# A change to a kernel

A Trainium2 kernel in raw Bass. Each change is traced through the code before it is run; then its result is given, and at the end why.

## The inputs

From the reference program:

~~~python
kernel_name = 'mk_gnn_resnorm_d1_gnn_r8_10d2af'
~~~

The reference program's inputs, by name, type and shape:

~~~text
x: float32 [6250, 256]
src: int32 [206250]
dst: int32 [206250]
edge_attr_16: float32 [206250, 16]
edge_attr_4: float32 [206250, 4]
L0_gnn_W_up0: float32 [64, 64]
L0_gnn_W_up1: float32 [64, 64]
L0_gnn_M1: float32 [16, 64]
L0_gnn_M2: float32 [64, 64]
L0_gnn_M3: float32 [64, 64]
L0_gnn_M4: float32 [64, 256]
L0_gnn_W_lin0: float32 [64, 64]
L0_gnn_W_lin1: float32 [64, 64]
L0_gnn_Wsc0: float32 [64, 64]
L0_gnn_Wsc1: float32 [64, 64]
L0_gnn_Wc0: float32 [64, 5]
L0_gnn_Wc1: float32 [64, 4]
L0_gnn_WB0: float32 [64, 64]
L0_gnn_WB1: float32 [64, 64]
L0_gnn_gamma0: float32 [64]
L0_gnn_beta0: float32 [64]
L0_gnn_gamma1: float32 [64]
~~~

## The kernel

This version passes the check below. Parts that the changes do not touch are left out, as marked.

~~~python
from contextlib import ExitStack
import concourse.bass as bass
from concourse import mybir
P = 128
C = 64
COMP = 4
F = COMP * C
R = 16
N = 6250
E = 206250
G = 4
U = 4
W = 32
SETCOLS = G // 2 * P
PAIRCOLS = 2 * SETCOLS
# ... lines 16 to 21 stand in the diff
CH = 200
CHUNKS = HALF // CH
UPT = 5
XRING = 4
OUTRING = 3
UPCHUNKS = NODES // (UPT * P)
NTILES = HALF // P
RING = 5
# ... lines 30 to 36 stand in the diff
f32 = mybir.dt.float32
f32r = mybir.dt.float32r
i32 = mybir.dt.int32
u32 = mybir.dt.uint32
ALU = mybir.AluOpType
ACT = mybir.ActivationFunctionType
# ... lines 43 to 54 stand in the diff
     (2, 3, 0), (3, 3, 1), (2, 2, 2), (3, 2, 3)),
)
STARTS = SCHEDULE[0][:4]
STOPS = SCHEDULE[1][-4:]
def build(nc, x_pairs, x_sets, src, dst, sh, rbf, w, out):
    up_table = nc.dram_tensor("up_table", (NODES, F), f32, kind="Internal").ap()
    with ExitStack() as whole:
        def sb(name, shape, dt=f32, ctx=whole):
            return ctx.enter_context(nc.sbuf_tensor(name, shape, dt))
        def sem(name):
            return whole.enter_context(nc.semaphore(name))
        wts = sb("wts", [P, 11, P])
        m1d = sb("m1d", [2 * R, P])
        m4 = sb("m4", [P, F])
        wc0 = sb("wc0", [P, 5])
        wc1 = sb("wc1", [P, 4])
        gamma0 = sb("gamma0", [P, 1])
        beta0 = sb("beta0", [P, 1])
        gamma1 = sb("gamma1", [P, 1])
        ident = sb("ident", [P, P])
        pair = sb("pair", [P, P])
        eps = sb("eps", [P, 1])
        fold = sb("fold", [P, W])
        acc = sb("acc", [P, 2, ACCW])
        x_all = sb("x_all", [P, COMP, HALF])
        with ExitStack() as edges:
            src_all = sb("src_all", [P, TILES], u32, edges)
            rel = sb("rel", [P, TILES], f32, edges)
            sh_all = sb("sh_all", [P, TILES, COMP], f32, edges)
            start_row = sb("start_row", [1, GROUPS], i32, edges)
            passes = sb("passes", [1, 1], i32, edges)
            columns = sb("columns", [P, W], f32, edges)
            rbf_first = sb("rbf_first", [2 * R, 2, PAIRCOLS], f32, edges)
            sh_loaded = sem("sh_loaded")
            prepare(nc, w, x_pairs, src, dst, sh, rbf, rbf_first, wts, m1d, m4, wc0, wc1, gamma0, beta0, gamma1, ident, pair,
                    fold, eps, acc, up_table, src_all, rel, sh_all, start_row, passes, columns, sh_loaded, sem)
            edge_phase(nc, edges, rbf, rbf_first, x_sets, x_all, up_table, m1d, m4, wts, fold, acc, src_all, rel, sh_all,
                       start_row, passes, columns, sh_loaded, sem)
        with ExitStack() as nodes:
            node_phase(nc, nodes, x_all, wts, wc0, wc1, gamma0, beta0, gamma1, ident, pair, eps, acc, out, sem)
def prepare(nc, w, x_pairs, src, dst, sh, rbf, rbf_first, wts, m1d, m4, wc0, wc1, gamma0, beta0, gamma1, ident, pair, fold, eps,
            acc, up_table, src_all, rel, sh_all, start_row, passes, columns, sh_loaded, sem):
# ... lines 97 to 107 left out
    moved = sem("up_moved")
# ... lines 109 to 112 left out
    blocks = GROUPS // TBLOCK
    lo, hi = slice(0, C), slice(C, 2 * C)
    LOWEST, SPREAD, HIGHEST = 2, 4, 8
    with ExitStack() as ctx:
        def sb(name, shape, dt=f32):
            return ctx.enter_context(nc.sbuf_tensor(name, shape, dt))
        xin = sb("xin", [P, XRING, 2, UPT * P])
        up_out = sb("up_out", [P, OUTRING, UPT, F])
        dst_i = sb("dst_i", [P, TILES], i32)
        iota_i = sb("iota_i", [P, W], i32)
        low = sb("low", [P, GROUPS])
        low_t = sb("low_t", [TBLOCK, blocks])
        low_b = sb("low_b", [TBLOCK, blocks, P])
        start = sb("start", [P, GROUPS])
# ... lines 127 to 129 left out
        up_ps = ctx.enter_context(nc.psum_tensor("up_ps", [P, 2, UPT + 1, F], f32))
        window_ps = ctx.enter_context(nc.psum_tensor("window_ps", [P, 2, 512], f32))
        rows = up_table.rearrange("(p n) f -> p n f", p=P)
        block = ctx.enter_context(nc.Block())
        @block.sync
        def _(sp):
            def load(c):
                if c >= XRING:
                    sp.wait_ge(product, c - XRING + 1)
                sp.dma_start(xin[:, c % XRING], x_pairs[:, c]).then_inc(x_loaded[c % XRING], 16)
            sp.wait_ge(up_cleared, 1)
            for tile, a, b in ((UP_A, "W_up0", "W_up1"), (UP_B, "W_up1", "W_up1")):
                sp.dma_start(wts[lo, tile, lo], w[a]).then_inc(up_weights, 16)
                sp.dma_start(wts[hi, tile, hi], w[b]).then_inc(up_weights, 16)
            load(0)
            sp.dma_start(dst_i[:, :], dst).then_inc(dst_loaded, 16)
            for c in range(1, UPCHUNKS):
                load(c)
            sp.dma_start(src_all[:, :], src).then_inc(src_loaded, 16)
            for g in range(2):
                sp.dma_start(rbf_first[:, g, :], rbf[g]).then_inc(src_loaded, 16)
            sp.wait_ge(src_loaded, 48)
        @block.tensor
        def _(pe):
            def multiply(c):
                pe.wait_ge(x_loaded[c % XRING], c // XRING * 16 + 16)
                if c >= 2:
                    pe.wait_ge(moved, c - 1)
                for t in range(UPT):
                    nc.tensor.matmul(up_ps[:, c % 2, t, 0:P], xin[:, c % XRING, 0, t * P:(t + 1) * P],
                                     wts[:, UP_A, :], start=True, stop=True)
                    last = nc.tensor.matmul(up_ps[:, c % 2, t, P:2 * P], xin[:, c % XRING, 1, t * P:(t + 1) * P],
                                            wts[:, UP_B, :], start=True, stop=True)
                last.then_inc(product, 1)
# ... lines 164 to 168 left out
            for k in range(blocks):
                last = nc.tensor.transpose(window_ps[0:TBLOCK, 0, k * P:(k + 1) * P],
                                           low[:, k * TBLOCK:(k + 1) * TBLOCK], ident[:, :])
            last.then_inc(transposed, 1)
# ... lines 173 to 175 left out
            for k in range(blocks):
                last = nc.tensor.matmul(window_ps[:, 1, k * TBLOCK:(k + 1) * TBLOCK], low_b[:, k, :],
                                        ident[0:TBLOCK, 0:TBLOCK], start=True, stop=True)
            last.then_inc(transposed, 1)
            for c in range(4, UPCHUNKS):
# ... lines 181 to 184 left out
        def _(act):
            for c in range(UPCHUNKS):
# ... lines 187 to 189 left out
                nc.scalar.activation(up_out[:, c % OUTRING], up_ps[:, c % 2, 0:UPT, :], ACT.Identity).then_inc(moved, 1)
                act.wait_ge(moved, c + 1)
                act.dma_start(rows[:, c * UPT:(c + 1) * UPT, :], up_out[:, c % OUTRING]).then_inc(stored[c % OUTRING], 16)
            act.dma_start(sh_all[:, :, :], sh).then_inc(sh_loaded, 16)
            for b in range(OUTRING):
                act.wait_ge(stored[b], 16 * -(-(UPCHUNKS - b) // OUTRING))
        @block.gpsimd
        def _(pool):
            nc.gpsimd.iota(iota_i[:, :], pattern=[[1, W]], base=0, channel_multiplier=0).then_inc(iota_made, 1)
            nc.gpsimd.memset(ident[:, :], 0.0).then_inc(zeroed, 1)
            nc.gpsimd.memset(pair[:, :], 0.0).then_inc(zeroed, 1)
# ... lines 201 to 209 left out
            for r in range(2):
                put(m1d[r * R:(r + 1) * R, r * C:(r + 1) * C], w["M1"])
            for tile, name in ((M2D, "M2"), (M3D, "M3"), (WB0D, "WB0"), (WB1D, "WB1"), (SC0D, "Wsc0"),
                               (SC1D, "Wsc1")):
                put(wts[lo, tile, lo], w[name])
                put(wts[hi, tile, hi], w[name])
            put(wts[lo, LIN0_LO, lo], w["W_lin0"])
            put(wts[lo, LIN1_LO, lo], w["W_lin1"])
            put(wts[hi, LIN1_HI, lo], w["W_lin1"])
# ... lines 219 to 223 left out
            for n, shift in enumerate((0, C, -C)):
                nc.gpsimd.affine_select(out=pair[:, :], in_=pair[:, :], compare_op=ALU.not_equal, fill=1.0,
                                        base=shift, pattern=[[-1, P]], channel_multiplier=1).then_inc(made, 1)
                pool.wait_ge(made, n + 2)
            for n in range(P // W):
                nc.gpsimd.affine_select(out=fold[:, :], in_=fold[:, :], compare_op=ALU.not_equal, fill=1.0,
                                        base=-W * n, pattern=[[-1, W]], channel_multiplier=1).then_inc(made, 1)
                pool.wait_ge(made, n + 5)
        @block.vector
        def _(dve):
            count = [0]
            def step(ins):
                count[0] += 1
                ins.then_inc(done, 1)
                dve.wait_ge(done, count[0])
            nc.vector.memset(wts[:, UP_A:UP_B + 1, :], 0.0).then_inc(up_cleared, 1)
            nc.vector.memset(wts[:, UP_B + 1:, :], 0.0).then_inc(cleared, 1)
            nc.vector.memset(m1d[:, :], 0.0).then_inc(cleared, 1)
# ... lines 242 to 246 left out
            step(nc.vector.tensor_reduce(low[:, :], rel[:, :].rearrange("p (g t) -> p g t", t=G), X, ALU.min))
            assert count[0] == LOWEST
            dve.wait_ge(transposed, 1)
            step(nc.vector.tensor_reduce(low_t[:, :],
                                         window_ps[0:TBLOCK, 0, :].rearrange("g (k p) -> g k p", p=P), X, ALU.min))
            step(nc.vector.tensor_copy(low_b[:, :, :], low_t[:, :].unsqueeze(2).broadcast_to([TBLOCK, blocks, P])))
            assert count[0] == SPREAD
            nc.vector.memset(acc[:, :, :], 0.0)
            dve.wait_ge(transposed, 2)
            step(nc.vector.tensor_copy(start[:, :], window_ps[:, 1, 0:GROUPS]))
            step(nc.vector.tensor_copy(start_row[:, :], start[0:1, :]))
            rel3 = rel[:, :].rearrange("p (g t) -> p g t", t=G)
            step(nc.vector.tensor_tensor(rel3, rel3, start[:, :].unsqueeze(2).broadcast_to([P, GROUPS, G]),
                                         ALU.subtract))
            step(nc.vector.tensor_reduce(high[:, :], rel[:, :], X, ALU.max))
            assert count[0] == HIGHEST
            dve.wait_ge(weights, 16 * 29)
            nc.vector.tensor_scalar(m4[:, 3 * C:4 * C], m4[:, 3 * C:4 * C], 3.0 ** -0.5, None,
                                    ALU.mult).then_inc(scaled, 1)
            dve.wait_ge(transposed, 3)
            step(nc.vector.tensor_reduce(high_1[:, :], window_ps[0:1, 0, 0:P], X, ALU.max))
            step(nc.vector.tensor_copy(high_i[:, 0:1], high_1[:, :]))
# ... lines 269 to 279 stand in the diff
    xg = sb("xg", [P, U, G, F])
# ... lines 281 to 291 stand in the diff
    gathered = [sem(f"gathered{b}") for b in range(U)]
    idx_staged = sem("idx_staged")
    gather_gate = sem("gather_gate")
    tile_gate = sem("tile_gate")
    x_all_loaded = sem("x_all_loaded")
    mlp_product = sem("mlp_product")
    mlp_active = sem("mlp_active")
    radial_ready = sem("radial_ready")
    columns_made = sem("columns_made")
    onehot_made = sem("onehot_made")
    shot_made = sem("shot_made")
    prod_ready = sem("prod_ready")
    summed = sem("summed")
    moved = sem("moved")
    folded = sem("folded")
    added = sem("added")
    per_pass = [*rbf_loaded, x_all_loaded, idx_staged, gather_gate, tile_gate, mlp_product, mlp_active, radial_ready, columns_made,
                onehot_made, shot_made, prod_ready, summed, moved, folded, added]
    n_passes = nc.values_load(passes[0:1, 0:1], min_val=1, max_val=N // W + 1)
    with nc.Fori(0, n_passes) as k:
        earlier = k * (16 * G * (GROUPS // U))
# ... lines 313 to 415 stand in the diff
                    nc.vector.tensor_tensor(
# ... lines 417 to 428 stand in the diff
                        o[:, :, 0:5:4, :], rad[:, :, 0:2 * C].rearrange("p t (s c) -> p t s c", c=C),
                        rows[:, :, 0:C].unsqueeze(2).broadcast_to([P, G, 2, C]), ALU.mult)
                    nc.vector.tensor_tensor(
                        o[:, :, 1:4, :], rad[:, :, 2 * C:3 * C].unsqueeze(2).broadcast_to([P, G, 3, C]),
                        vector_rows, ALU.mult)
# ... lines 434 to 504 stand in the diff
                            else:
                                o = o.rearrange("n (s c) -> n s c", c=C)[:, 0:harmonic + 1:harmonic, :]
                                terms = terms[:, 4 + harmonic:3:-harmonic, :]
                            last = nc.tensor.matmul(o, shot[:, b, tile, harmonic, :], terms,
# ... lines 509 to 554 stand in the diff
            @block.vector
            def _(dve):
                nc.vector.tensor_scalar(rel[:, :], rel[:, :], float(-W), None, ALU.add)
                nc.vector.tensor_scalar(start_row[:, :], start_row[:, :], float(W), float(N), ALU.add, ALU.min)
def node_phase(nc, ctx, x_all, wts, wc0, wc1, gamma0, beta0, gamma1, ident, pair, eps, acc, out, sem):
    def sb(name, shape, dt=f32):
        return ctx.enter_context(nc.sbuf_tensor(name, shape, dt))
    o_all = sb("o_all", [P, COMP, HALF])
    sums = sb("sums", [P, 2, CHUNKS])
    tot = sb("tot", [P, 4])
    stat = sb("stat", [P, 12])
    dense_phase(nc, wts, wc0, wc1, x_all, o_all, sums, acc, sem)
    norm_scales(nc, gamma0, beta0, gamma1, pair, eps, o_all, sums, tot, stat, sem)
    finish(nc, x_all, o_all, stat, ident, eps, out, sem)
def dense_phase(nc, wts, wc0, wc1, x_all, o_all, sums, acc, sem):
    a_ready = sem("a_ready")
    squares = sem("squares")
    lines = sem("lines")
    poly = sem("poly")
# ... lines 574 to 576 left out
    with ExitStack() as ctx:
        def sb(name, shape):
            return ctx.enter_context(nc.sbuf_tensor(name, shape, f32))
        sq = sb("sq", [P, 2, COMP, CH])
        line = sb("line", [P, 2, 2, CH])
        vv = sb("vv", [P, 2, CH])
        q = sb("q", [P, 2, 2, CH])
        basis = sb("basis", [P, 2, COMP, CH])
        junk = sb("junk", [P, 2, 3, CH])
        a_ps = ctx.enter_context(nc.psum_tensor("a_ps", [P, 2, COMP, 256], f32))
        o_ps = ctx.enter_context(nc.psum_tensor("o_ps", [P, 2, COMP, 256], f32))
        block = ctx.enter_context(nc.Block())
        @block.tensor
        def _(pe):
            def linear(i, b):
                j = i * 2 + b
                if not first(j, 2):
                    pe.wait_ge(b_ready, j - 1)
                for k in range(COMP):
                    wide = (LIN0_LO, LIN1_HI, LIN1_LO, LIN1_HI)[k]
                    for s in range(2):
                        node = j * CH + s * HALF
                        last = nc.tensor.matmul(a_ps[s * C:(s + 1) * C, b, k, 0:CH], wts[:, wide, 0:C],
                                                acc[:, k // 2, node:node + CH], start=True, stop=True)
                last.then_inc(a_ready, 1)
            def outputs(i, b):
                j = i * 2 + b
                if not first(j, 2):
                    pe.wait_ge(o_moved, j - 1)
                pe.wait_ge(b_ready, j + 1)
                for k in range(COMP):
                    nc.tensor.matmul(o_ps[:, b, k, 0:CH], wts[:, SC1D if k else SC0D, :],
                                     x_all[:, k, bass.ds(j * CH, CH)], start=True, stop=False)
                    last = nc.tensor.matmul(o_ps[:, b, k, 0:CH], wts[:, WB1D if k else WB0D, :],
                                            basis[:, b, k, :], start=False, stop=True)
                last.then_inc(o_ready, 1)
            for b in range(2):
                linear(0, b)
            for i in range(CHUNKS // 2):
                for b in range(2):
                    if i < CHUNKS // 2 - 1:
# ... lines 618 to 620 left out
        def _(act):
            def read(i, b):
                j = i * 2 + b
                act.wait_ge(a_ready, j + 1)
                if not first(j, 2):
                    act.wait_ge(b_ready, j - 1)
                nc.scalar.activation(sq[:, b], a_ps[:, b, :, 0:CH], ACT.Square).then_inc(squares, 1)
                for n, wc in enumerate((wc0, wc1)):
                    last = nc.scalar.activation(line[:, b, n, :], a_ps[:, b, 0, 0:CH], ACT.Identity,
                                                bias=wc[:, 0:1], scale=wc[:, 1:2])
                last.then_inc(lines, 1)
            def move(i, b):
                j = i * 2 + b
                act.wait_ge(o_ready, j + 1)
                nc.scalar.activation(o_all[:, 0, bass.ds(j * CH, CH)], o_ps[:, b, 0, 0:CH], ACT.Identity,
                                     accum_out=sums[:, 0, bass.ds(j, 1)])
                nc.scalar.activation(o_all[:, 1:COMP, bass.ds(j * CH, CH)], o_ps[:, b, 1:COMP, 0:CH], ACT.Identity)
                if not first(j, 2):
                    act.wait_ge(o_moved, j - 1)
                nc.scalar.activation(junk[:, b], o_ps[:, b, 1:COMP, 0:CH], ACT.Square,
                                     accum_out=sums[:, 1, bass.ds(j, 1)]).then_inc(o_moved, 1)
            def step(i):
                for b in range(2):
                    read(i, b)
                    move(i - 1, b)
# ... lines 646 to 648 left out
            with act.Fori(2, CHUNKS // 2) as i:
                step(i)
            for b in range(2):
                move(CHUNKS // 2 - 1, b)
        @block.vector
        def _(dve):
            def step(i, b):
                j = i * 2 + b
                dve.wait_ge(squares, j + 1)
                nc.vector.tensor_tensor(vv[:, b], sq[:, b, 1], sq[:, b, 2], ALU.add).then_inc(poly, 1)
                dve.wait_ge(lines, j + 1)
                nc.vector.scalar_tensor_tensor(q[:, b, 0], sq[:, b, 0], wc0[:, 3:4], line[:, b, 0], ALU.mult, ALU.add)
                dve.wait_ge(poly, j * 5 + 1)
                nc.vector.tensor_tensor(vv[:, b], vv[:, b], sq[:, b, 3], ALU.add)
                nc.vector.scalar_tensor_tensor(q[:, b, 1], sq[:, b, 0], wc1[:, 2:3], line[:, b, 1], ALU.mult, ALU.add)\
                  .then_inc(poly, 1)
                dve.wait_ge(poly, j * 5 + 2)
                nc.vector.scalar_tensor_tensor(q[:, b, 0], vv[:, b], wc0[:, 4:5], q[:, b, 0], ALU.mult, ALU.add)\
                  .then_inc(poly, 1)
                nc.vector.scalar_tensor_tensor(q[:, b, 1], vv[:, b], wc1[:, 3:4], q[:, b, 1], ALU.mult, ALU.add)\
                  .then_inc(poly, 1)
                dve.wait_ge(poly, j * 5 + 3)
                nc.vector.tensor_tensor(q[:, b, 0], a_ps[:, b, 0, 0:CH], q[:, b, 0], ALU.mult).then_inc(poly, 1)
                dve.wait_ge(poly, j * 5 + 4)
                if not first(j, 2):
                    dve.wait_ge(o_ready, j - 1)
                nc.vector.tensor_tensor(basis[:, b, 1:COMP, :], a_ps[:, b, 1:COMP, 0:CH],
                                        q[:, b, 1].unsqueeze(1).broadcast_to([P, 3, CH]), ALU.mult)
                dve.wait_ge(poly, j * 5 + 5)
                nc.vector.scalar_tensor_tensor(basis[:, b, 0, :], vv[:, b], wc0[:, 2:3], q[:, b, 0], ALU.mult, ALU.add)\
                  .then_inc(b_ready, 1)
# ... lines 680 to 685 left out
def norm_scales(nc, gamma0, beta0, gamma1, pair, eps, o_all, sums, tot, stat, sem):
# ... lines 687 to 689 left out
    with ExitStack() as ctx:
# ... lines 691 to 695 left out
        def _(dve):
            count = [0]
            def step(ins):
                count[0] += 1
                ins.then_inc(dve_step, 1)
                dve.wait_ge(dve_step, count[0])
# ... lines 702 to 715 left out
        def _(pe):
            pe.wait_ge(dve_step, 2)
            nc.tensor.matmul(ps[:, 0:2], pair[:, :], part[:, 0:2], start=True, stop=True).then_inc(pe_step, 1)
            pe.wait_ge(act_step, 2)
            pe.wait_ge(dve_step, 4)
            nc.tensor.matmul(ps[:, 2:3], pair[:, :], part[:, 2:3], start=True, stop=True).then_inc(pe_step, 1)
# ... lines 722 to 730 left out
def finish(nc, x_all, o_all, stat, ident, eps, out, sem):
# ... lines 732 to 744 left out
    with ExitStack() as ctx:
        y = ctx.enter_context(nc.sbuf_tensor("y", [P, RING, COMP, P], f32))
        st = ctx.enter_context(nc.sbuf_tensor("st", [P, RING, 2, 6], f32))
        mv = ctx.enter_context(nc.sbuf_tensor("mv", [P, RING, 2, 2], f32))
# ... lines 749 to 751 left out
        res = ctx.enter_context(nc.sbuf_tensor("res", [P, RING, 2, F], f32))
        y_ps = ctx.enter_context(nc.psum_tensor("y_ps", [P, RING, 2, F], f32))
        block = ctx.enter_context(nc.Block())
        @block.vector
        def _(dve):
            def vectors(i, b):
# ... lines 758 to 761 left out
                nc.vector.scalar_tensor_tensor(y[:, b, 1:COMP, :], o_all[:, 1:COMP, cols],
                                               stat[:, SCALE1:SCALE1 + 1], x_all[:, 1:COMP, cols],
                                               ALU.mult, ALU.add).then_inc(y1_made, 1)
            def statistics(i, b):
                dve.wait_ge(y_turned, i * RING + b + 1)
                for s in range(2):
                    last = nc.vector.bn_stats(st[:, b, s, :], y_ps[:, b, s, :])
                last.then_inc(ln_stats, 1)
            def moments(i, b):
                dve.wait_ge(ln_stats, i * RING + b + 1)
                dve.sem_inc(ln_gate, 1)
                for s in range(2):
                    last = nc.vector.bn_aggr(mv[:, b, s, :], st[:, b, s, :])
                last.then_inc(ln_moments, 1)
# ... lines 776 to 782 left out
            def step(i, b, ahead=True):
                statistics(i, b)
                if not first(i * RING + b):
                    inverses(*step_at(i, b, -1, RING))
                if ahead:
                    vectors(*step_at(i, b, 2, RING))
                if not first(i * RING + b):
                    shifts(*step_at(i, b, -1, RING))
                moments(i, b)
# ... lines 792 to 803 left out
        def _(pool):
            def scalars(i, b):
                g = i * RING + b
                pool.wait_ge(y0_scaled, g + 1)
                nc.gpsimd.tensor_tensor(y[:, b, 0, :], y[:, b, 0, :], x_all[:, 0, bass.ds(g * P, P)],
                                        ALU.add).then_inc(y0_made, 1)
# ... lines 810 to 815 left out
        def _(act):
# ... lines 817 to 826 left out
            def results(i, b):
# ... lines 828 to 831 left out
                for s in range(2):
                    last = nc.scalar.activation(res[:, b, s, :], y_ps[:, b, s, :], ACT.Identity,
                                                bias=shift[:, b, s:s + 1], scale=rstd[:, b, s:s + 1])
                last.then_inc(res_made, 1)
            def step(i, b, ahead=True):
                if ahead:
                    scale(*step_at(i, b, 3, RING))
                square_root(i, b)
                if not first(i * RING + b):
                    results(*step_at(i, b, -1, RING))
# ... lines 842 to 852 left out
        def _(pe):
            def step(i, b):
                g = i * RING + b
                pe.wait_ge(y0_made, g + 1)
                pe.wait_ge(y1_made, g + 1)
                if not first(g, RING):
                    pe.wait_ge(res_made, g - RING + 1)
                vector = y_ps[:, b, :, C:F].rearrange("p s (c k) -> p k s c", k=3)
                for k in range(COMP):
                    last = nc.tensor.transpose(vector[:, k - 1] if k else y_ps[:, b, :, 0:C], y[:, b, k, :],
                                               ident[:, :])
                last.then_inc(y_turned, 1)
# ... lines 865 to 870 left out
        def _(sp):
            def store(i, b, rows=(P, P)):
                g = i * RING + b
                sp.wait_ge(res_made, g + 1)
# ... lines 875 to 884 left out
            for b in range(RING):
                sp.wait_ge(stored[b], 32 * last_i + (32 if last_i * RING + b <= LAST_FULL else 16))
# ... lines 887 to 920 left out
~~~

## The check

Each version is built for the chip and then run in the instruction-level simulator with its race detector on. The run must end, and the outputs must be finite and agree with the reference within bounds. A version can fail by a data race, a semaphore race, a deadlock, NaN or inf, wrong values, a read of memory that it has not written, or a refusal by the build. The simulator fills memory that was never written with NaN and refuses most reads of bytes that still belong to an earlier tile. The race detector takes semaphore waits and drains, with what follows from them, as order. Queue order serves between TensorE's matmuls and transposes, except in the row-tile case below; on another engine it does not order a compute instruction's write after an earlier compute instruction's read, whatever the distance. It also counts as data races, when nothing orders them, two engines on one PSUM bank and 32-partition quadrant, reads included; two matmuls from different row tiles of one tiling mode into one bank and quadrant; and two Pool instructions in which different Q7 cores both read or both write the same 16 partitions, the cores being counted from each operand's start partition. A wait on an engine's compute instruction covers its earlier compute instructions. Most reads of SBUF or PSUM bytes last written under another tensor's name are refused, padding included.

## Change 1, to the kernel above

~~~diff
--- before.py
+++ after.py
@@ -16,6 +16,8 @@
 GROUPS = -(-E // (U * G * P)) * U
 USED = -(-E // (G * P))
 LAST_I = GROUPS // U - 1
+PAIRS = GROUPS // 2
+AHEAD = 6
 TILES = GROUPS * G
 HALF = -(-N // (2 * P)) * P
 NODES = 2 * HALF
@@ -30,7 +32,7 @@
 ACCW = NODES + W
 EPS = 1e-5
 TBLOCK = 101
-assert USED - LAST_I * U == 3 and HALF % CH == 0 and NTILES % RING == 0 and CHUNKS % 2 == 0 and UPCHUNKS % 2 == 0 and GROUPS % TBLOCK == 0
+assert USED - LAST_I * U == 3 and U == 4 and HALF % CH == 0 and NTILES % RING == 0 and CHUNKS % 2 == 0 and UPCHUNKS % 2 == 0 and GROUPS % TBLOCK == 0
 LAST_FULL = (N - HALF) // P
 LAST_ROWS = N - HALF - LAST_FULL * P
 UP_A, UP_B, M2D, M3D, WB0D, WB1D, SC0D, SC1D, LIN0_LO, LIN1_LO, LIN1_HI = range(11)
@@ -43,12 +45,8 @@
 X = mybir.AxisListType.X
 def first(step, count=1):
     return isinstance(step, int) and step < count
-def following(i, b, count=1):
-    return (i, b + count) if b + count < U else (i + 1, b + count - U)
 def step_at(i, b, d, unroll):
     return i + (b + d) // unroll, (b + d) % unroll
-def preceding(i, b, count=1):
-    return (i, b - count) if b >= count else (i - 1, b - count + U)
 SCHEDULE = (
     ((0, 0, 0), (1, 0, 1), (0, 1, 2), (1, 1, 3), (0, 2, 2), (1, 2, 3), (0, 3, 2), (1, 3, 3)),
     ((2, 0, 0), (3, 0, 1), (2, 1, 2), (3, 1, 3),
@@ -269,11 +267,25 @@
             step(nc.vector.tensor_scalar(high_i[:, 1:2], high_i[:, 0:1], W.bit_length() - 1, None,
                                          ALU.arith_shift_right))
             step(nc.vector.tensor_scalar(passes[:, :], high_i[:, 1:2], 1.0, None, ALU.add))
+FIRST_LAYERS = ((0, 0), (1, 0), (2, 0), (0, 1), (1, 1), (0, 2))
+assert len(FIRST_LAYERS) == AHEAD
+def to_come(w, count):
+    return not isinstance(w, int) or w + count < PAIRS
+def exists(pair, r):
+    return not isinstance(pair, int) or pair * 2 + r < USED
+def run(engine, wave):
+    for w in range(4):
+        wave(*divmod(w, 2))
+    with engine.Fori(2, LAST_I - 1) as i:
+        for q in range(2):
+            wave(i, q)
+    for w in range(PAIRS - 4, PAIRS + 2):
+        wave(*divmod(w, 2))
 def edge_phase(nc, ctx, rbf, rbf_first, x_sets, x_all, up_table, m1d, m4, wts, fold, acc, src_all, rel, sh_all, start_row,
                passes, columns, sh_loaded, sem):
     def sb(name, shape, dt=f32):
         return ctx.enter_context(nc.sbuf_tensor(name, shape, dt))
-    idx = sb("idx", [P, U, G], u32)
+    idx = sb("idx", [P, 2, 2 * G], u32)
     rbf_t = sb("rbf_t", [2 * R, 2, PAIRCOLS])
     hid = sb("hid", [P, 2, PAIRCOLS])
     r3 = sb("r3", [P, 2, PAIRCOLS])
@@ -281,11 +293,11 @@
     prod = sb("prod", [P, 2, G, 8, C])
     shot = sb("shot", [P, U, G, COMP, W])
     quarters = sb("quarters", [P, 2, F])
-    mlp_ps = ctx.enter_context(nc.psum_tensor("mlp_ps", [P, PAIRCOLS], f32))
+    mlp_ps = ctx.enter_context(nc.psum_tensor("mlp_ps", [P, 2, PAIRCOLS], f32))
     radial_ps = ctx.enter_context(nc.psum_tensor("radial_ps", [P, 2, G, F], f32))
-    sum_ps = ctx.enter_context(nc.psum_tensor("sum_ps", [P, 512], f32))
+    sum_ps = ctx.enter_context(nc.psum_tensor("sum_ps", [P, 2, F], f32))
     shared_ps = ctx.enter_context(nc.psum_tensor("shared_ps", [P, 512], f32))
-    folded_ps = shared_ps[:, 0:2 * W].rearrange("p (h w) -> p h w", h=2)
+    folded_ps = shared_ps[:, 0:4 * W].rearrange("p (r h w) -> p r h w", r=2, h=2)
     onehot_ps = shared_ps[:, P:P + G * W].rearrange("p (t w) -> p t w", t=G)
     columns_ps = shared_ps[:, 2 * P:2 * P + W]
     rbf_loaded = [sem(f"rbf_loaded{q}") for q in range(2)]
@@ -313,103 +325,95 @@
         with nc.Block() as block:
             @block.sync
             def _(sp):
-                def load(i, q):
-                    if not first(i, 2):
-                        sp.wait_ge(mlp_product, (i - 1) * 6 + q * 3 + 1)
-                    sp.dma_start(rbf_t[:, q, :], rbf[bass.ds(i * 2 + q, 1), :, :].rearrange("a r c -> r (a c)"))\
-                      .then_inc(rbf_loaded[q], 16)
-                for q in range(2):
-                    load(1, q)
+                def load(p, ring):
+                    if not first(p, 4):
+                        sp.wait_ge(mlp_product, p * 3 - 6)
+                    sp.dma_start(rbf_t[:, ring, :], rbf[bass.ds(p, 1), :, :].rearrange("a r c -> r (a c)"))\
+                      .then_inc(rbf_loaded[ring], 16)
+                def loads(i):
+                    for q in range(2):
+                        load(i * 2 + q, q)
+                loads(1)
                 cuts = [2 + (LAST_I - 1) * k // (COMP + 1) for k in range(COMP + 2)]
                 with sp.Fori(cuts[0], cuts[1]) as i:
-                    for q in range(2):
-                        load(i, q)
+                    loads(i)
                 for k in range(COMP):
                     sp.dma_start(x_all[:, k, :], x_sets[:, k, :]).then_inc(x_all_loaded, 16)
                     with sp.Fori(cuts[k + 1], cuts[k + 2]) as i:
-                        for q in range(2):
-                            load(i, q)
+                        loads(i)
                 sp.wait_ge(x_all_loaded, 16 * COMP)
             @block.scalar
             def _(act):
-                def stage(i, b):
-                    nc.scalar.copy(idx[:, b, :], src_all[:, bass.ds((i * U + b) * G, G)]).then_inc(idx_staged, 1)
-                def restage(i, b):
-                    act.wait_ge(gathered[b], earlier + (i + 1) * (16 * G))
-                    stage(i + 1, b)
-                def hidden(i, q, layer):
-                    act.wait_ge(mlp_product, i * 6 + q * 3 + layer + 1)
-                    o = hid[:, layer] if layer < 2 else r3[:, q]
-                    nc.scalar.activation(o, mlp_ps[:, :], ACT.Silu).then_inc(mlp_active, 1)
-                def move(i, b):
-                    g = i * U + b
+                def stage(p, ring):
+                    nc.scalar.copy(idx[:, ring, :], src_all[:, bass.ds(p * (2 * G), 2 * G)]).then_inc(idx_staged, 1)
+                def hidden(n, bank, layer, pair=None, ring=None):
+                    act.wait_ge(mlp_product, n + 1)
+                    if layer == 2 and not first(pair, 2):
+                        act.wait_ge(radial_ready, pair * 2 - 2)
+                    o = hid[:, layer] if layer < 2 else r3[:, ring]
+                    nc.scalar.activation(o, mlp_ps[:, bank, :], ACT.Silu).then_inc(mlp_active, 1)
+                def move(g, ring):
                     act.wait_ge(summed, g + 1)
                     if not first(g, 2):
                         act.wait_ge(folded, g - 1)
-                    nc.scalar.activation(quarters[:, b % 2, :], sum_ps[:, 0:F], ACT.Identity)\
-                      .then_inc(moved, 1)
-                def step(i, q, to_hide=True, to_stage=True):
-                    g = i * U + 2 * q
-                    ahead = (i, 1) if q == 0 else (i + 1, 0)
-                    if to_hide:
-                        hidden(*ahead, 0)
-                    if not first(g) and (to_stage or q == 0):
-                        back_i, back_b = preceding(i, 2 * q)
-                        if not (isinstance(back_i, int) and (back_i + 1) * U + back_b >= USED):
-                            restage(back_i, back_b)
-                    if to_hide:
-                        hidden(*ahead, 1)
-                    if not first(g):
-                        move(*preceding(i, 2 * q))
-                    if to_hide:
-                        hidden(*ahead, 2)
-                    if to_stage:
-                        restage(i, 2 * q)
-                    move(i, 2 * q)
-                for b in range(U):
-                    stage(0, b)
-                for layer in range(3):
-                    hidden(0, 0, layer)
-                for q in range(2):
-                    step(0, q)
-                with act.Fori(1, LAST_I) as i:
-                    for q in range(2):
-                        step(i, q)
-                step(LAST_I, 0, to_stage=False)
-                step(LAST_I, 1, to_hide=False, to_stage=False)
+                    nc.scalar.activation(quarters[:, ring, :], sum_ps[:, ring, :], ACT.Identity).then_inc(moved, 1)
+                def wave(i, q):
+                    w = i * 2 + q
+                    n = w * 3 + AHEAD
+                    if not first(w, 2):
+                        for r in range(2):
+                            if exists(w - 2, r):
+                                move((w - 2) * 2 + r, r)
+                    if to_come(w, 1):
+                        hidden(n, 3 * q % 2, 2, w + 1, (q + 1) % 2)
+                    if to_come(w, 2):
+                        hidden(n + 1, (3 * q + 1) % 2, 1)
+                    if not first(w) and to_come(w, 1):
+                        for r in range(2):
+                            act.wait_ge(gathered[(2 * q - 2 + r) % U],
+                                        earlier + ((i + 1) if q else i) * (16 * G))
+                        stage(w + 1, (q + 1) % 2)
+                    if to_come(w, 3):
+                        hidden(n + 2, 3 * q % 2, 0)
+                for p in range(2):
+                    stage(p, p)
+                for n, (layer, pair) in enumerate(FIRST_LAYERS):
+                    hidden(n, n % 2, layer, pair, pair % 2)
+                run(act, wave)
             @block.gpsimd
             def _(pool):
-                def gather(b):
-                    for t in range(G):
-                        nc.gpsimd.indirect_dma_start(
-                            out=xg[:, b, t, :], out_offset=None, in_=up_table[:, :],
-                            in_offset=bass.IndirectOffsetOnAxis(ap=idx[:, b, t:t + 1], axis=0))\
-                          .then_inc(gathered[b], 16)
-                def regather(i, b):
-                    pool.wait_ge(prod_ready, i * U + b - U + 1)
-                    pool.wait_ge(idx_staged, i * U + b + 1)
+                def gather(p, q):
+                    if not first(p, 2):
+                        pool.wait_ge(prod_ready, p * 2 - 2)
+                    if not first(p, 2):
+                        pool.wait_ge(summed, p * 2 - 2)
+                    pool.wait_ge(idx_staged, p + 1)
                     pool.sem_inc(gather_gate, 1)
-                    gather(b)
-                for b in range(U):
-                    pool.wait_ge(idx_staged, b + 1)
-                    gather(b)
+                    for r in range(2):
+                        if exists(p, r):
+                            for t in range(G):
+                                nc.gpsimd.indirect_dma_start(
+                                    out=xg[:, 2 * q + r, t, :], out_offset=None, in_=up_table[:, :],
+                                    in_offset=bass.IndirectOffsetOnAxis(
+                                        ap=idx[:, q, r * G + t:r * G + t + 1], axis=0))\
+                                  .then_inc(gathered[2 * q + r], 16)
+                for q in range(2):
+                    gather(q, q)
                 with pool.Fori(1, LAST_I) as i:
-                    for b in range(U):
-                        regather(i, b)
-                for b in range(USED - LAST_I * U):
-                    regather(LAST_I, b)
+                    for q in range(2):
+                        gather(i * 2 + q, q)
+                for q in range(2):
+                    gather(LAST_I * 2 + q, q)
             @block.vector
             def _(dve):
-                def onehots(i, b):
-                    g = i * U + b
+                def onehots(g):
                     if not first(g):
                         dve.wait_ge(shot_made, g)
                     nc.vector.tensor_tensor(
                         onehot_ps, columns_ps.unsqueeze(1).broadcast_to([P, G, W]),
                         rel[:, bass.ds(g * G, G)].unsqueeze(2).broadcast_to([P, G, W]), ALU.is_equal)\
                       .then_inc(onehot_made, 1)
-                def harmonics(i, b):
-                    g = i * U + b
+                def harmonics(g, b):
                     dve.wait_ge(onehot_made, g + 1)
                     if not first(g, U):
                         dve.wait_ge(summed, g - U + 1)
@@ -417,12 +421,11 @@
                         shot[:, b, :, :, :], onehot_ps.unsqueeze(2).broadcast_to([P, G, COMP, W]),
                         sh_all[:, bass.ds(g * G, G), :].unsqueeze(3).broadcast_to([P, G, COMP, W]), ALU.mult)\
                       .then_inc(shot_made, 1)
-                def products(i, b):
-                    g = i * U + b
+                def products(g, b, round):
                     if not first(g, 2):
                         dve.wait_ge(summed, g - 1)
                     dve.wait_ge(radial_ready, g + 1)
-                    dve.wait_ge(gathered[b], earlier + (i + 1) * (16 * G))
+                    dve.wait_ge(gathered[b], earlier + round * (16 * G))
                     rad, rows, o = radial_ps[:, b % 2], xg[:, b], prod[:, b % 2]
                     vector_rows = rows[:, :, C:F].rearrange("p t (s c) -> p t s c", c=C)
                     nc.vector.tensor_tensor(
@@ -434,71 +437,65 @@
                     nc.vector.tensor_tensor(
                         o[:, :, 5:8, :], rad[:, :, 3 * C:F].unsqueeze(2).broadcast_to([P, G, 3, C]),
                         vector_rows, ALU.mult).then_inc(prod_ready, 1)
-                def add(i, b):
-                    g = i * U + b
+                def add(g, ring):
                     start = dve.value_load(start_row[0:1, bass.ds(g, 1)], min_val=0, max_val=N)
                     dve.wait_ge(folded, g + 1)
                     if not first(g):
                         dve.wait_ge(added, g)
                     window = acc[:, :, bass.ds(start, W)]
-                    nc.vector.tensor_tensor(window, folded_ps, window, ALU.add).then_inc(added, 1)
-                def step(i, b, ahead=True):
-                    if not first(i * U + b, 2):
-                        add(*preceding(i, b, 2))
-                    if ahead:
-                        onehots(*following(i, b))
-                        harmonics(*following(i, b))
-                    products(i, b)
+                    nc.vector.tensor_tensor(window, folded_ps[:, ring], window, ALU.add).then_inc(added, 1)
+                def wave(i, q):
+                    w = i * 2 + q
+                    for r in range(2):
+                        if not first(w) and exists(w - 1, r):
+                            products(w * 2 - 2 + r, (2 * q - 2 + r) % U, (i + 1) if q else i)
+                        if exists(w, r):
+                            onehots(w * 2 + r)
+                            harmonics(w * 2 + r, 2 * q + r)
+                        if not first(w, 2) and exists(w - 2, r):
+                            add((w - 2) * 2 + r, r)
                 nc.vector.tensor_copy(columns_ps, columns[:, :]).then_inc(columns_made, 1)
                 dve.wait_ge(sh_loaded, 16)
                 dve.wait_ge(columns_made, 1)
-                onehots(0, 0)
-                harmonics(0, 0)
-                for b in range(U):
-                    step(0, b)
-                with dve.Fori(1, LAST_I) as i:
-                    for b in range(U):
-                        step(i, b)
-                for b in range(USED - LAST_I * U):
-                    step(LAST_I, b, ahead=LAST_I * U + b + 1 < USED)
-                for g in range(USED - 2, USED):
-                    add(LAST_I, g - LAST_I * U)
+                run(dve, wave)
             @block.tensor
             def _(pe):
                 lo, hi = slice(0, C), slice(C, 2 * C)
                 halves = (lo, hi)
-                def layer(i, q, n):
-                    if n == 0:
-                        if not first(i):
-                            pe.wait_ge(rbf_loaded[q], i * 16)
-                        if not (first(i) and q == 0):
-                            pe.wait_ge(mlp_active, i * 6 + q * 3)
-                        pe.sem_inc(tile_gate, 1)
-                        data = (rbf_first if first(i) else rbf_t)[:, q, :]
-                        last = nc.tensor.matmul(mlp_ps[:, :], m1d[:, :], data, start=True, stop=True)
-                    else:
-                        pe.wait_ge(mlp_active, i * 6 + q * 3 + n)
-                        last = nc.tensor.matmul(mlp_ps[:, :], wts[:, M2D + n - 1, :], hid[:, n - 1, :], start=True, stop=True)
-                    last.then_inc(mlp_product, 1)
-                def radial(i, b):
-                    g = i * U + b
-                    q, r = divmod(b, 2)
-                    pe.wait_ge(mlp_active, i * 6 + q * 3 + 3)
+                def first_layer(n, bank, pair, ring, round):
+                    if not first(pair, 2):
+                        pe.wait_ge(rbf_loaded[ring], round * 16)
+                    if not first(n, 2):
+                        pe.wait_ge(mlp_active, n - 1)
+                    pe.sem_inc(tile_gate, 1)
+                    data = (rbf_first if first(pair, 2) else rbf_t)[:, ring, :]
+                    nc.tensor.matmul(mlp_ps[:, bank, :], m1d[:, :], data, start=True, stop=True).then_inc(mlp_product, 1)
+                def later_layer(n, bank, layer, active):
+                    pe.wait_ge(mlp_active, active)
+                    nc.tensor.matmul(mlp_ps[:, bank, :], wts[:, M2D + layer - 1, :], hid[:, layer - 1, :],
+                                     start=True, stop=True).then_inc(mlp_product, 1)
+                def radial(w, q, r):
+                    g = w * 2 + r
+                    if r == 0:
+                        pe.wait_ge(mlp_active, FIRST_LAYERS.index((2, 0)) + 1 if first(w) else w * 3 + AHEAD - 2)
                     if not first(g, 2):
                         pe.wait_ge(prod_ready, g - 1)
                     pe.sem_inc(tile_gate, 1)
                     for n in range(2):
                         for c in range(2):
-                            last = nc.tensor.matmul(radial_ps[:, b % 2, 2 * c + n, :],
+                            last = nc.tensor.matmul(radial_ps[:, r, 2 * c + n, :],
                                                     r3[halves[c], q, r * SETCOLS + n * P:r * SETCOLS + (n + 1) * P], m4[halves[c], :],
                                                     start=True, stop=True)
                     last.then_inc(radial_ready, 1)
-                def segment_sum(i, b):
-                    g = i * U + b
+                def segment_sum(g, b):
                     pe.wait_ge(prod_ready, g + 1)
+                    if not first(g, 2):
+                        pe.wait_ge(moved, g - 1)
+                    pe.wait_ge(shot_made, g + 1)
+                    pe.sem_inc(tile_gate, 1)
                     for part in range(2):
                         for tile, harmonic, quarter in SCHEDULE[part]:
-                            o = sum_ps[quarter * W:(quarter + 1) * W, 0:F]
+                            o = sum_ps[quarter * W:(quarter + 1) * W, b % 2, :]
                             terms = prod[:, b % 2, tile]
                             if harmonic == 0:
                                 terms = terms[:, 0:4, :]
@@ -509,46 +506,37 @@
                                                     start=(tile, harmonic, quarter) in STARTS,
                                                     stop=(tile, harmonic, quarter) in STOPS, skip_group_check=True)
                     last.then_inc(summed, 1)
-                def folding(i, b):
-                    g = i * U + b
+                def folding(g, ring):
                     pe.wait_ge(moved, g + 1)
-                    if isinstance(g, int) and g + 2 >= USED:
-                        pe.wait_ge(added, g)
-                    else:
-                        pe.wait_ge(shot_made, g + 3)
+                    if not first(g, 2):
+                        pe.wait_ge(added, g - 1)
                     for h in range(2):
-                        last = nc.tensor.matmul(folded_ps[:, h, :], quarters[:, b % 2, h * P:(h + 1) * P],
+                        last = nc.tensor.matmul(folded_ps[:, ring, h, :], quarters[:, ring, h * P:(h + 1) * P],
                                                 fold[:, :], start=True, stop=True)
                     last.then_inc(folded, 1)
-                def step(i, q, ahead=True, odd=True):
-                    b = 2 * q
-                    g = i * U + b
-                    next_pair = (i, 1) if q == 0 else (i + 1, 0)
-                    if ahead:
-                        layer(*next_pair, 0)
-                    radial(i, b)
-                    if ahead:
-                        layer(*next_pair, 1)
-                    if not first(g):
-                        folding(*preceding(i, b, 2))
-                        segment_sum(*preceding(i, b))
-                    if ahead:
-                        layer(*next_pair, 2)
-                    if odd:
-                        radial(i, b + 1)
-                    if not first(g):
-                        folding(*preceding(i, b))
-                    segment_sum(i, b)
-                for n in range(3):
-                    layer(0, 0, n)
-                for q in range(2):
-                    step(0, q)
-                with pe.Fori(1, LAST_I) as i:
-                    for q in range(2):
-                        step(i, q)
-                step(LAST_I, 0)
-                step(LAST_I, 1, ahead=False, odd=False)
-                folding(LAST_I, 2)
+                def wave(i, q):
+                    w = i * 2 + q
+                    n = w * 3 + AHEAD
+                    if to_come(w, 1):
+                        later_layer(n, 3 * q % 2, 2, n - 1)
+                    if to_come(w, 2):
+                        later_layer(n + 1, (3 * q + 1) % 2, 1, n)
+                    for r in range(2):
+                        if not first(w, 2) and exists(w - 2, r):
+                            folding((w - 2) * 2 + r, r)
+                    if to_come(w, 3):
+                        first_layer(n + 2, 3 * q % 2, w + 3, (q + 1) % 2, i + 1 + q)
+                    for r in range(2):
+                        if not first(w) and exists(w - 1, r):
+                            segment_sum(w * 2 - 2 + r, (2 * q - 2 + r) % U)
+                        if exists(w, r):
+                            radial(w, q, r)
+                for n, (layer, pair) in enumerate(FIRST_LAYERS):
+                    if layer == 0:
+                        first_layer(n, n % 2, pair, pair % 2, pair // 2)
+                    else:
+                        later_layer(n, n % 2, layer, n)
+                run(pe, wave)
         for s in [*per_pass]:
             nc.gpsimd.sem_clear(s)
         with nc.Block() as block:
~~~

### Trace

1. Hunks in order.
 - Constants: PAIRS, AHEAD and the assert `U == 4` are added; `following` and `preceding` go.
 - New helpers: FIRST_LAYERS, `to_come`, `exists`, `run`.
 - `idx` becomes [P, 2, 8], the same bytes.
 - PSUM: `mlp_ps` becomes [P, 2, 512], `sum_ps` [P, 2, 256], and `folded_ps` gets a ring of two inside `shared_ps`.
 - SP: `load(p, ring)` waits on `mlp_product`.
 - ACT: `stage`, `hidden`, `move` and `wave`, with waits on `radial_ready`, `summed`, `folded` and `gathered`.
 - Pool: gathers run by pair, waiting on `prod_ready`, `summed` and `idx_staged`.
 - DVE: `wave` runs products, onehots, harmonics and add.
 - PE: layers are skewed over pairs. `segment_sum` waits on `prod_ready`, `moved` and `shot_made`; `folding` waits on `moved` and `added`.

2. Numbers. GROUPS = 404, USED = 403, LAST_I = 100, PAIRS = 202. `run` gives w = 0..3, then i = 2..98 (w = 4..197), then 198..203, with no gap. `exists(201, 1)` is 403 < 403, false, so group 403 is skipped wherever `exists` is asked.

3. PSUM space. `mlp_ps` takes 2 banks, `radial_ps` 2·4·256·4 B = 8 KiB = 4 banks, `sum_ps` 2·256·4 B = 2 KiB = 1 bank, `shared_ps` 1 bank. That is exactly 8, so the build has room. Both rings of `sum_ps` lie in one bank, and both rings of `folded_ps` lie in one bank with the one-hots.

4. MLP pipeline. Layer n uses bank n % 2. Wave 0 gives n = 6 (L2, pair 1, bank 0), 7 (L1, pair 2, bank 1), 8 (L0, pair 3, bank 0). Wave 1 gives 9, 10, 11 on banks 1, 0, 1. Is bank 0 free at n = 6? `later_layer(n, 3 * q % 2, 2, n - 1)` waits for active ≥ 5, so hidden 4 has read bank 0 and written `hid[:, 1]`. At n = 7 active ≥ 6 covers hidden 5; at n = 8 active ≥ 7 covers hidden 6. `hid` reuse is covered because hidden n waits for product n+1, which covers earlier matmuls. The MLP banks are sound.

5. `rbf_t`. L0 of pair m is n = 3m-1, so its product count is 3m. `load(p)` waits for 3p-6 = 3(p-2), the earlier user of the ring. Rounds: wave 0 uses pair 3, ring 1, round 1; wave 1 uses pair 4, ring 0, round 2. Both counts match. Loads cover i = 1..100, pairs 2..201.

6. `r3`. Radial w waits for active 3w+4 (L2 of pair w is n = 3w+3); for w = 0 the value is 3. Hidden L2 of pair w+1 waits for radial_ready 2w, the last reader of that ring. Closed.

7. `idx`, gathers. `stage(w+1)` overwrites the ring of pair w-1 after waiting for both `gathered` semaphores: for w = 2 slots 2 and 3 at 64, for w = 3 slots 0 and 1 at 128. Both are the right counts. `xg` slots are reused after prod_ready 2p-2, which is both products of pair p-2. Closed.

8. Can it deadlock? In wave w, ACT moves 2w-4 and 2w-3, which need sums from PE wave w-1. PE's foldings need those moves. DVE products 2w-2 need radials from PE wave w-1; products 2w-1 come after add(2w-4), which needs folding(2w-4), issued before `segment_sum(2w-2)`. `gather(p)` needs `stage(p)` from ACT wave p-1 and products of pair p-2 from DVE wave p-1. No cycle appears, and the last waves 202 and 203 drain with guarded calls.

9. `sum_ps` bank. Can ACT read one ring while PE writes the other? Wave w = 1: PE issues `segment_sum(0)`, `radial(1,·,0)`, then `segment_sum(1)`, whose waits are prod_ready ≥ 2 and shot_made ≥ 2 (`moved` is skipped by `first(g, 2)`). ACT's `move(0)` is first in its wave 2 and waits only for `summed` ≥ 1. Before it, ACT needs mlp_product ≤ 12, and product 12 is `first_layer(11)`, issued before `segment_sum(0)`; it also needs the gathers of pair 0, themselves not behind sum 1. So nothing orders `move(0)`, reading `sum_ps[:, 0, :]`, against `segment_sum(1)`, writing `sum_ps[quarter..., 1, :]`. They share the bank and all four quadrants.

10. Does a middle trip get an order? At w = 10, `segment_sum(18)` follows folding(17), which waited for moved ≥ 18, so it is safe. `segment_sum(19)` waits for `moved` ≥ 18, meaning move(17). `move(18)` needs `summed` ≥ 19 only. DVE's products(19) wait for summed ≥ 18, radial_ready ≥ 20 and gathers, none of which imply move(18). The pair stays unordered on every odd group. The Trainium skill's PSUM page says that two engines on one bank and quadrant collide even at disjoint columns, and that guarding must be by bank and quadrant, not by address.

11. `shared_ps` bank. The old `pe.wait_ge(shot_made, g + 3)` in `folding` is gone. PE wave 2: folding(0) waits for moved ≥ 1; folding(1) waits for moved ≥ 2, its `added` wait being skipped. DVE's add(0) waits for folded ≥ 1 and reads `folded_ps[:, 0]` while folding(1) may write `folded_ps[:, 1]` in the same bank. In general folding(g) waits for `added` ≥ g-1, which leaves add(g-1) free. DVE's `onehots(4)` in wave 2 waits only on `shot_made` and queue predecessors, so it too is unordered with folding(0). This is a second conflict of the same kind.

12. Do the values suffer from `start` clearing the bank? The sums of group g are complete before PE begins group g+1, so clearing the bits loses no running sum. No separate value fault follows.

13. Weighing. Build space fits, waits can all be met, and indices and counts agree. The double buffering of `sum_ps` and `folded_ps` separates columns but not banks. The earliest collision candidate is move(0) against `segment_sum(1)`, then add(0) and onehots(4) against the foldings. No semaphore path orders them and they recur across some 200 waves, so the race detector is expected to report a PSUM bank conflict.

Verdict before the run: it fails with a data race (chance of passing: 4 in 100).

### Result

The version failed with a data race.

~~~text
PsumBankConflict: PSUM bank conflict (core 0): PE WRITE(sum_ps) and the earlier Activation READ(sum_ps) both use PSUM bank 6, partitions 0-31, and nothing orders them: the earlier instruction is Activation instruction #37 and engine PE is only synchronized with Activation instructions through #33.
Prior Instruction I-621 : ACT Activation wait:S[summed]>=1 out=[dt.float32@quarters_set:[[512, 128], [1, 256]]] in=[dt.float32@sum_ps_set:[[512, 128], [1, 256]], 0, 1, 0] func=ActivationFunctionType.Identity  update:S[moved]++1
Current Instruction I-1711 :  PE Matmult out=[dt.float32@sum_ps_set+256:[[512, 32], [1, 256]]] in=[dt.float32@prod_set+2048:[[4096, 128], [1, 256]], dt.float32@shot_set+512:[[2048, 128], [1, 32]]] start_tensor_calc=True stop_tensor_calc=False tile_size=(128, 32) tile_position=(0, 0) 
~~~

## Trying a fix

Step 9 found this fault, and step 10 its repetition: I-621 is `move` reading ring 0 of `sum_ps`, Activation #37, while PE, synchronized through #33, runs I-1711 into ring 1 at +256, in the same bank 6. Step 11's conflict in `shared_ps` is mended too.

~~~diff
--- before.py
+++ after.py
@@ -490,6 +490,6 @@
                 def segment_sum(g, b):
                     pe.wait_ge(prod_ready, g + 1)
-                    if not first(g, 2):
-                        pe.wait_ge(moved, g - 1)
+                    if not first(g):
+                        pe.wait_ge(moved, g)
                     pe.wait_ge(shot_made, g + 1)
                     pe.sem_inc(tile_gate, 1)
@@ -509,6 +509,8 @@
                 def folding(g, ring):
                     pe.wait_ge(moved, g + 1)
-                    if not first(g, 2):
-                        pe.wait_ge(added, g - 1)
+                    if isinstance(g, int) and g + 5 > USED:
+                        pe.wait_ge(added, g)
+                    else:
+                        pe.wait_ge(shot_made, g + 5)
                     for h in range(2):
                         last = nc.tensor.matmul(folded_ps[:, ring, h, :], quarters[:, ring, h * P:(h + 1) * P],
~~~

Each sum now follows the previous move. Each folding follows `harmonics(g + 4)`, or `add(g - 1)` from group 399 on, and DVE's next access to that bank is `add(g)`, which waits for the folding. The new risk is deadlock: `move(2w-2)` opens ACT wave w+1, but all that ACT wave w needs is issued before `segment_sum(2w-1)`. `harmonics(2w+1)` needs only sums of PE wave w-1. The counts close; a hidden fault remains possible. Chance of passing: 88 in 100.

The patched version deadlocked.

~~~text
DeadlockException: Deadlock detected!
simulate(): machine quiescent with 5 timeline(s) still parked — deadlock:
  Core 0: PE waits for ACT, ACT waits for PE.
  The program has branches, so an instruction said to be still to come may never run.
  Core 0: PE is stuck at I-2259 (EventSemaphore, just before kernel.py:505): moved (Sem140) is 398 and must be >= 399. ACT I-621 (Activation, kernel.py:359) adds 1 on each pass of its loop, and ACT is stuck in that loop at I-804; 18 more instructions would add to it.
  Core 0: ACT is stuck at I-804 (EventSemaphore, just before kernel.py:354): mlp_product (Sem132) is 606 and must be >= 607. PE I-1641 (Matmult, kernel.py:472) adds 1 on each pass of its loop, and PE is stuck in that loop at I-2259; 29 more instructions would add to it.
[cut]
~~~

### A second try, on top of the first

The bank conflict is no longer what stops the run; a second fault that it hid now shows. 202 pairs of three layers make 606 products. In wave 199 `to_come(w, 3)` is false, so number 605 is skipped, yet wave 200 still computes `n = w * 3 + AHEAD` = 606. Its `hidden(n, ...)` for pair 201 therefore waits for 607 while all 606 have come, and ACT never reaches `move(398)` in wave 201, for which PE waits with `moved` at 398. The same slip stands in `radial`: for w = 201 it asks `mlp_active` for 607. Both counts need 606 there. PE's own `later_layer` must keep n - 1 = 605, since that count means the last second-layer `hidden` is done.

~~~diff
--- before.py
+++ after.py
@@ -366,5 +366,5 @@
                                 move((w - 2) * 2 + r, r)
                     if to_come(w, 1):
-                        hidden(n, 3 * q % 2, 2, w + 1, (q + 1) % 2)
+                        hidden(n if to_come(w, 2) else n - 1, 3 * q % 2, 2, w + 1, (q + 1) % 2)
                     if to_come(w, 2):
                         hidden(n + 1, (3 * q + 1) % 2, 1)
@@ -478,5 +478,6 @@
                     g = w * 2 + r
                     if r == 0:
-                        pe.wait_ge(mlp_active, FIRST_LAYERS.index((2, 0)) + 1 if first(w) else w * 3 + AHEAD - 2)
+                        last_active = w * 3 + AHEAD - 2 if to_come(w, 1) else PAIRS * 3
+                        pe.wait_ge(mlp_active, FIRST_LAYERS.index((2, 0)) + 1 if first(w) else last_active)
                     if not first(g, 2):
                         pe.wait_ge(prod_ready, g - 1)
~~~

Only waves 200 and 201 change: both waits now ask for 606, the whole count, so they still cover the last product and the last `hidden`. The bank is 0 on both engines in wave 200, after `hidden` number 604 has read it. The other tail counts close: `radial_ready` 403, `idx_staged` 202, and `added` for foldings 399 to 402. The run has already passed the main loop; a fault in the last three waves remains possible. Chance of passing: 90 in 100.

The patched version passed the check.

The pass confirms the orders and the tail counts together; no run tested the `shared_ps` wait alone, and the patched version was not run on a chip. The first forecast's "The counts close" was false, and so, at w = 200, was its sentence that all that ACT wave w needs is issued before `segment_sum(2w-1)`: product 607 is never issued, and the run hung. Nor does `harmonics(2w+1)` need only sums of PE wave w-1: it stands behind `add(2w-4)` on DVE, which waits for `folding(2w-4)` of PE wave w; that folding is issued before `folding(2w-3)`, so no cycle comes of it. The fault is cured. Given up is any overlap of a sum with the previous `move`, and of a folding with the previous `add`, so neither the `sum_ps` ring nor the `folded_ps` ring buys any. Still unmended, and older than the change: `earlier` allows 101 rounds a pass, but `gathered[3]` gets 100.

## Why change 1 failed

The rule is that of the Trainium skill's PSUM page: two engines that access one bank and quadrant at the same time collide, disjoint columns included. On a chip, accesses that overlap would raise the error and could return wrong reads. Before the change, `folding(*preceding(i, b))` with its wait on `moved` stood ahead of `segment_sum(i, b)`. For the hang: a wait must not ask for more than all the increments issued, the tail's included.

The trace in hindsight. The verdict was right. Steps 9 and 10 decided it, and step 3's layout puts both rings in one bank.

False steps:
- Step 6, "L2 of pair w is n = 3w+3": counted in issue order, it is 605 for w = 201, since wave 199 issues only two layers. The radial wait of 607 exceeded the total of 606.
- Step 8, "the last waves 202 and 203 drain with guarded calls", and step 13, "waits can all be met, and indices and counts agree": at w = 200 `hidden` waited for product 607. The first try's run hung there.
- Step 4, "Layer n uses bank n % 2": in issue order, layer 605 uses bank 0. "hidden n waits for product n+1" fails at the same place, where the layer's number in the code is 606.
- Step 5, "L0 of pair m is n = 3m-1": for pairs 0 and 1 it is 0 and 3. This is harmless, since the waits of `load` refer only to pairs from 2 on.
- Step 10, "`move(18)` needs `summed` ≥ 19 only": it also waits for `folded` ≥ 17. This is harmless, since `folding(16)` is issued before `segment_sum(18)`, so the pair stays unordered.

Step 11's `shared_ps` conflict follows from the code, but no run reported it. The patched version orders it by `shot_made` ≥ g + 5 in `folding`, or `added` ≥ g in the tail, and by the wait on `folded` in `add`.

To carry over. When the halves of a ring, or different tensors, share one PSUM bank, check that any two engines' accesses to a common 32-partition quadrant of it are ordered, whatever the columns, reads against reads included. When a software pipeline skips stages in its tail, recount the semaphore targets that are still computed by the steady-state formula.
